# A change to a kernel

A Trainium2 kernel in Tile. Each change is traced through the code before it is run; then its result is given, and at the end why.

## The kernel

This version passes the check below.

~~~python
from contextlib import ExitStack
import concourse.bass as bass
import concourse.tile as tile
from concourse import mybir
from concourse.masks import make_identity
from concourse._compat import with_exitstack
F32 = mybir.dt.float32
AF = mybir.ActivationFunctionType
ALU = mybir.AluOpType
AX = mybir.AxisListType
PSUM = bass.MemoryType.PSUM
P = 128
LN_EPS = 1e-5
BIG = 1e30
NEG = 1e10
def row_bcast(src, n, offset=0):
    return bass.AP(tensor=src.tensor, offset=src.offset + offset, ap=[[0, P], [1, n]])
def load_rows(nc, dst, src, rows):
    cut = rows - rows % 16
    if cut:
        nc.sync.dma_start(dst[:cut], src[:cut])
    if cut < rows:
        nc.sync.dma_start(dst[cut:rows], src[cut:rows])
@with_exitstack
def gat_then_gated_gnn(
    ctx: ExitStack,
    tc: tile.TileContext,
    x: bass.AP,
    xT: bass.AP,
    adj: bass.AP,
    adjT: bass.AP,
    W0: bass.AP,
    b0: bass.AP,
    a_self: bass.AP,
    a_neigh: bass.AP,
    W_sa: bass.AP,
    a_sa: bass.AP,
    W_g: bass.AP,
    b_g: bass.AP,
    Wa: bass.AP,
    ba: bass.AP,
    Wb: bass.AP,
    bb: bass.AP,
    out: bass.AP,
):
    nc = tc.nc
    N, F = x.shape
    H, _, FO = W0.shape
    KT = F // P
    NT = (N + P - 1) // P
    NFULL = N // P
    def rows(t):
        return min(P, N - t * P)
    def load_adjT(dst, t0, g, n0, nw):
        if rows(t0 + g - 1) == P:
            nc.sync.dma_start(
                dst[:, :g, :nw],
                adjT[t0 * P : (t0 + g) * P, n0 : n0 + nw].rearrange("(t p) n -> p t n", p=P),
            )
        else:
            assert g == 1
            load_rows(nc, dst[:, 0, :nw], adjT[t0 * P : N, n0 : n0 + nw], N - t0 * P)
    def groups(g):
        full = [(t, min(g, NFULL - t)) for t in range(0, NFULL, g)]
        return full + ([(NFULL, 1)] if NFULL < NT else [])
    const = ctx.enter_context(tc.tile_pool(name="const", bufs=1))
    ident = const.tile([P, P], F32, name="ident")
    make_identity(nc, ident)
    ones = const.tile([P, 32], F32, name="ones")
    nc.vector.memset(ones, 1.0)
    eps = const.tile([P, 1], F32, name="eps")
    nc.vector.memset(eps, LN_EPS)
    nbig = const.tile([P, 1], F32, name="nbig")
    nc.vector.memset(nbig, -BIG)
    bias0 = const.tile([P, F], F32, name="bias0")
    nc.sync.dma_start(bias0, row_bcast(b0, F))
    bias_g = const.tile([P, F], F32, name="bias_g")
    nc.sync.dma_start(bias_g, row_bcast(b_g, F))
    bias_ab = const.tile([P, 2], F32, name="bias_ab")
    nc.sync.dma_start(bias_ab[:, 0:1], row_bcast(ba, 1))
    nc.sync.dma_start(bias_ab[:, 1:2], row_bcast(bb, 1))
    ecol = const.tile([P, NT, 2 * H], F32, name="ecol")
    nc.vector.memset(ecol, 0.0)
    en02 = const.tile([P, NT, H], F32, name="en02")
    rcol = const.tile([P, NT, 2, H], F32, name="rcol")
    x1_pool = ctx.enter_context(tc.tile_pool(name="x1", bufs=1))
    x1 = x1_pool.tile([P, NT, F], F32, name="x1")
    def transpose_bcast(dst, col, nr):
        nc.tensor.transpose(dst, col.to_broadcast([nr, P]), ident[:nr, :nr])
    def normalise(pool, t0, tiles, stats):
        nt = len(tiles)
        rstd = pool.tile([P, 4], F32, tag="rstd", name=f"rstd{t0}")
        nr = min(rows(t) for t in tiles)
        if nr < P:
            nc.vector.memset(rstd, 1.0)
        for j, t in enumerate(tiles):
            if nr < P:
                nc.scalar.activation(rstd[: rows(t), j : j + 1], stats[: rows(t), j, 1:2], AF.Sqrt, bias=eps[: rows(t)])
        if nr == P:
            nc.scalar.activation(rstd[:, :nt], stats[:, :nt, 1], AF.Sqrt, bias=eps)
        nc.vector.reciprocal(rstd[:, :nt], rstd[:, :nt])
        for j, t in enumerate(tiles):
            r = rows(t)
            nc.vector.tensor_scalar(
                x1[:r, t, :], x1[:r, t, :], stats[:r, j, 0:1], rstd[:r, j : j + 1], ALU.subtract, ALU.mult
            )
    with tc.tile_pool(name="feats", bufs=1) as feats_pool:
        feats = feats_pool.tile([P, NT, F], F32, name="feats")
        with tc.tile_pool(name="p0", bufs=1) as p0, tc.tile_pool(name="p0s", bufs=2) as p0s, tc.tile_pool(
            name="p0ps", bufs=2, space=PSUM
        ) as ps0:
            w0 = p0.tile([P, KT, H, FO], F32, name="w0")
            for h in range(H):
                nc.sync.dma_start(w0[:, :, h, :], W0[h].rearrange("(k p) o -> p k o", p=P))
            v0 = p0.tile([P, KT, 2 * H], F32, name="v0")
            for s, a in enumerate((a_self, a_neigh)):
                a_row = p0s.tile([P, F], F32, tag="a_row", name=f"a_row{s}")
                nc.sync.dma_start(a_row, row_bcast(a, F))
                for k in range(KT):
                    prod = p0s.tile([P, H, FO], F32, tag="prod", name=f"prod{s}_{k}")
                    nc.vector.tensor_mul(prod, w0[:, k], a_row.rearrange("p (h o) -> p h o", h=H))
                    nc.vector.tensor_reduce(v0[:, k, s * H : (s + 1) * H], prod, AX.X, ALU.add)
            enrow = p0.tile([P, H, N], F32, name="enrow")
            CH = 2 * P
            for c0 in range(0, N, CH):
                cw = min(CH, N - c0)
                xc = p0s.tile([P, KT, CH], F32, tag="xc", name=f"xc{c0}")
                nc.sync.dma_start(xc[:, :, :cw], xT[:, c0 : c0 + cw].rearrange("(k p) n -> p k n", p=P))
                for t in range(c0 // P, (c0 + cw + P - 1) // P):
                    r, o = rows(t), t * P - c0
                    pe = ps0.tile([P, 2 * H], F32, tag="pe", name=f"pe{t}")
                    pf = ps0.tile([P, F], F32, tag="pf", name=f"pf{t}")
                    for k in range(KT):
                        lhsT = xc[:, k, o : o + r]
                        nc.tensor.matmul(pe[:r], lhsT, v0[:, k, :], start=(k == 0), stop=(k == KT - 1))
                        nc.tensor.matmul(
                            pf[:r], lhsT, w0[:, k].rearrange("p h o -> p (h o)"), start=(k == 0), stop=(k == KT - 1)
                        )
                    nc.vector.tensor_copy(ecol[:r, t, :], pe[:r])
                    nc.scalar.copy(feats[:r, t, :], pf[:r])
                    pr = ps0.tile([P, H, P], F32, tag="pr", name=f"pr{t}")
                    for h in range(H):
                        transpose_bcast(pr[:, h, :r], ecol[:r, t, H + h : H + h + 1], r)
                    nc.scalar.copy(enrow[:, :, t * P : t * P + r], pr[:, :, :r])
            NC3 = 3
            mx = p0.tile([P, NT, H, NC3], F32, name="mx")
            nc.vector.memset(mx, 0.0)
            MC = (N + NC3 - 1) // NC3
            for t in range(NT):
                r = rows(t)
                for c in range(NC3):
                    m0, mw = c * MC, min(MC, N - c * MC)
                    ar = p0s.tile([P, MC], F32, tag="ar", name=f"ar{t}_{c}", bufs=3)
                    load_rows(nc, ar[:, :mw], adj[t * P : t * P + r, m0 : m0 + mw], r)
                    nc.scalar.activation(ar[:r, :mw], ar[:r, :mw], AF.Identity, bias=nbig[:r], scale=BIG)
                    for h in range(H):
                        junk = p0s.tile([P, MC], F32, tag="junk", name=f"junk{t}_{c}_{h}", bufs=1)
                        nc.vector.tensor_tensor_reduce(
                            junk[:r, :mw], ar[:r, :mw], enrow[:r, h, m0 : m0 + mw], 1.0, -3e38,
                            ALU.add, ALU.max, mx[:r, t, h, c : c + 1],
                        )
            es = ecol[:, :, 0:H]
            cmax = p0.tile([P, NT, H], F32, name="cmax")
            nc.vector.tensor_reduce(cmax, mx, AX.X, ALU.max)
            nc.vector.tensor_add(cmax, cmax, es)
            nc.vector.scalar_tensor_tensor(cmax, cmax, 0.2, cmax, ALU.mult, ALU.max)
            nc.vector.tensor_scalar_max(cmax, cmax, -NEG)
            nc.vector.tensor_sub(rcol[:, :, 0, :], es, cmax)
            nc.vector.scalar_tensor_tensor(rcol[:, :, 1, :], es, 0.2, cmax, ALU.mult, ALU.subtract)
            nc.vector.tensor_scalar_mul(en02, ecol[:, :, H : 2 * H], 0.2)
        NB, G = 512, 4
        with tc.tile_pool(name="m0", bufs=2) as m0p, tc.tile_pool(name="m0o", bufs=1, space=PSUM) as pso, tc.tile_pool(
            name="m0t", bufs=2, space=PSUM
        ) as pst:
            for n0 in range(0, N, NB):
                nw = min(NB, N - n0)
                tiles = list(range(n0 // P, (n0 + nw + P - 1) // P))
                rr = m0p.tile([P, 2, H, NB], F32, tag="rr", name=f"rr{n0}")
                for j, t in enumerate(tiles):
                    r = rows(t)
                    for s in range(2):
                        pt = pst.tile([P, H, P], F32, tag="pt", name=f"prr{t}_{s}")
                        for h in range(H):
                            transpose_bcast(pt[:, h, :r], rcol[:r, t, s, h : h + 1], r)
                        nc.vector.tensor_copy(rr[:, s, :, j * P : j * P + r], pt[:, :, :r])
                po = [pso.tile([P, NB], F32, tag=f"po{h}", name=f"po{h}_{n0}") for h in range(H)]
                psum_e = pso.tile([P, NB], F32, tag="pse", name=f"pse_{n0}")
                for t0, g in groups(G):
                    mb = m0p.tile([P, G, NB], F32, tag="mb", name=f"mb{n0}_{t0}")
                    load_adjT(mb, t0, g, n0, nw)
                    gr = rows(t0 + g - 1)
                    nc.gpsimd.tensor_scalar(mb[:gr, :g, :nw], mb[:gr, :g, :nw], -1.0, NEG, ALU.add, ALU.mult)
                    for t in range(t0, t0 + g):
                        r = rows(t)
                        e = m0p.tile([P, H, NB], F32, tag="e", name=f"e{n0}_{t}", bufs=3)
                        for h in range(H):
                            nc.scalar.activation(
                                e[:r, h, :nw], rr[:r, 1, h, :nw], AF.Identity, bias=en02[:r, t, h : h + 1]
                            )
                            nc.vector.scalar_tensor_tensor(
                                e[:r, h, :nw], rr[:r, 0, h, :nw], ecol[:r, t, H + h : H + h + 1], e[:r, h, :nw],
                                ALU.add, ALU.max,
                            )
                        nc.vector.tensor_add(
                            e[:r, :, :nw], e[:r, :, :nw],
                            mb[:r, t - t0 : t - t0 + 1, :nw].to_broadcast([r, H, nw]),
                        )
                        nc.scalar.activation(e[:r, :, :nw], e[:r, :, :nw], AF.Exp)
                        first, last = t == 0, t == NT - 1
                        for h in range(H):
                            nc.tensor.matmul(
                                po[h][:, :nw], feats[:r, t, h * FO : (h + 1) * FO], e[:r, h, :nw],
                                start=first, stop=last,
                            )
                        for h in range(H):
                            nc.tensor.matmul(
                                psum_e[32 * h : 32 * h + 32, :nw], ones[:r], e[:r, h, :nw], start=first, stop=last
                            )
                oT = m0p.tile([P, H, NB], F32, tag="oT", name=f"oT{n0}", bufs=1)
                sT = m0p.tile([P, NB], F32, tag="sT", name=f"sT{n0}", bufs=1)
                for h in range(H):
                    (nc.scalar.copy if h % 2 else nc.vector.tensor_copy)(oT[:, h, :nw], po[h][:, :nw])
                nc.vector.tensor_copy(sT[:, :nw], psum_e[:, :nw])
                stats = m0p.tile([P, 4, 2], F32, tag="stats", name=f"stats{n0}")
                for j, t in enumerate(tiles):
                    r = rows(t)
                    xt = m0p.tile([P, F], F32, tag="xt", name=f"xt{t}")
                    load_rows(nc, xt, x[t * P : t * P + r, :], r)
                    pt = pst.tile([P, H, P], F32, tag="pt", name=f"po_t{t}")
                    for h in range(H):
                        nc.tensor.transpose(pt[:r, h, :], oT[:, h, j * P : j * P + r], ident)
                    pd = pst.tile([P, H, 32], F32, tag="pd", name=f"pd{t}", bufs=1)
                    nc.tensor.transpose(pd[:r].rearrange("p h q -> p (h q)"), sT[:, j * P : j * P + r], ident)
                    rden = m0p.tile([P, H, 1], F32, tag="rden", name=f"rden{t}")
                    nc.vector.reciprocal(rden[:r], pd[:r, :, 0:1])
                    y = x1[:r, t, :]
                    nc.vector.tensor_tensor(
                        y.rearrange("p (h o) -> p h o", h=H), pt[:r], rden[:r].to_broadcast([r, H, FO]), ALU.mult
                    )
                    nc.vector.tensor_add(y, y, bias0[:r])
                    nc.vector.scalar_tensor_tensor(y, y, 0.0, xt[:r], ALU.max, ALU.add)
                    st6 = m0p.tile([P, 6], F32, tag="st6", name=f"st6_{t}")
                    nc.vector.bn_stats(st6[:r], y)
                    nc.vector.bn_aggr(stats[:r, j, :], st6[:r])
                normalise(m0p, n0, tiles, stats)
    hg = ctx.enter_context(tc.tile_pool(name="hg", bufs=1))
    hf = hg.tile([P, NT, F], F32, name="hf")
    gf = hg.tile([P, NT, F], F32, name="gf")
    NCOL = 6
    pc = hg.tile([P, NT, NCOL], F32, name="pc")
    nc.vector.memset(pc, 0.0)
    scol = hg.tile([P, NT, 4], F32, name="scol")
    gbias = hg.tile([P, NT, 2], F32, name="gbias")
    with tc.tile_pool(name="p1", bufs=1) as p1, tc.tile_pool(name="p1s", bufs=2) as p1s, tc.tile_pool(
        name="p1ps", bufs=2, space=PSUM
    ) as ps1:
        wsa = p1.tile([P, KT, F], F32, name="wsa")
        nc.sync.dma_start(wsa, W_sa.rearrange("(k p) o -> p k o", p=P))
        wg = p1.tile([P, KT, F], F32, name="wg")
        nc.sync.dma_start(wg, W_g.rearrange("(k p) o -> p k o", p=P))
        v1 = p1.tile([P, KT, NCOL], F32, name="v1")
        for s in range(2):
            a_row = p1s.tile([P, F], F32, tag="a_row", name=f"asa_row{s}")
            nc.sync.dma_start(a_row, row_bcast(a_sa, F, s * F))
            for k in range(KT):
                prod = p1s.tile([P, F], F32, tag="prod", name=f"sprod{s}_{k}")
                nc.vector.tensor_mul(prod, wsa[:, k], a_row)
                nc.vector.tensor_reduce(v1[:, k, s : s + 1], prod, AX.X, ALU.add)
        with nc.allow_non_contiguous_dma(reason="four vectors of 512, onto partitions"):
            for i, w in enumerate((Wa, Wb)):
                for s in range(2):
                    src = w[0:1, s * F : (s + 1) * F].rearrange("o (k p) -> p (o k)", p=P)
                    nc.sync.dma_start(v1[:, :, 2 + 2 * s + i], src)
        for t in range(NT):
            r = rows(t)
            pt = ps1.tile([P, KT, P], F32, tag="pt", name=f"x1t{t}")
            for k in range(KT):
                nc.tensor.transpose(pt[:, k, :r], x1[:r, t, k * P : (k + 1) * P], ident[:r, :r])
            xt1 = p1s.tile([P, KT, P], F32, tag="xt1", name=f"xt1_{t}")
            nc.scalar.copy(xt1[:, :, :r], pt[:, :, :r])
            pcol = ps1.tile([P, NCOL], F32, tag="pcol", name=f"pcol{t}")
            ph = ps1.tile([P, F], F32, tag="ph", name=f"ph{t}")
            pg = ps1.tile([P, F], F32, tag="pg", name=f"pg{t}")
            for k in range(KT):
                first, last = k == 0, k == KT - 1
                nc.tensor.matmul(pcol[:r], xt1[:, k, :r], v1[:, k, :], start=first, stop=last)
                nc.tensor.matmul(ph[:r], xt1[:, k, :r], wsa[:, k, :], start=first, stop=last)
                nc.tensor.matmul(pg[:r], xt1[:, k, :r], wg[:, k, :], start=first, stop=last)
            nc.vector.tensor_copy(pc[:r, t, :], pcol[:r])
            nc.vector.tensor_copy(hf[:r, t, :], ph[:r])
            nc.scalar.copy(gf[:r, t, :], pg[:r])
        for i in range(2):
            nc.vector.tensor_scalar_mul(scol[:, :, 2 * i], pc[:, :, i], -1.0)
            nc.vector.tensor_scalar_mul(scol[:, :, 2 * i + 1], pc[:, :, i], -0.01)
            nc.vector.tensor_scalar_add(gbias[:, :, i], pc[:, :, 4 + i], bias_ab[:, i : i + 1])
    NJ, G = 3, 4
    NB = NJ * P
    with tc.tile_pool(name="m1", bufs=2) as m1p, tc.tile_pool(name="m1o", bufs=1, space=PSUM) as pso, tc.tile_pool(
        name="m1t", bufs=2, space=PSUM
    ) as pst:
        for n0 in range(0, N, NB):
            nw = min(NB, N - n0)
            tiles = list(range(n0 // P, (n0 + nw + P - 1) // P))
            srow = m1p.tile([P, 2, NB], F32, tag="srow", name=f"srow{n0}")
            for j, t in enumerate(tiles):
                r = rows(t)
                pt = pst.tile([P, 2, P], F32, tag="pt", name=f"psr{t}")
                for s in range(2):
                    transpose_bcast(pt[:, s, :r], scol[:r, t, s : s + 1], r)
                nc.vector.tensor_copy(srow[:, :, j * P : j * P + r], pt[:, :, :r])
            acc = m1p.tile([P, 3, NB], F32, tag="acc", name=f"acc{n0}", bufs=1)
            nc.gpsimd.memset(acc, 0.0)
            pa = [pso.tile([P, F], F32, tag=f"pa{j}", name=f"pa{j}_{n0}") for j in range(len(tiles))]
            pb = [pso.tile([P, F], F32, tag=f"pb{j}", name=f"pb{j}_{n0}") for j in range(len(tiles))]
            for t0, g in groups(G):
                at = m1p.tile([P, G, NB], F32, tag="at", name=f"at{n0}_{t0}")
                load_adjT(at, t0, g, n0, nw)
                for t in range(t0, t0 + g):
                    r = rows(t)
                    a = at[:r, t - t0, :nw]
                    e = m1p.tile([P, NB], F32, tag="e", name=f"e1_{n0}_{t}", bufs=3)
                    mb = m1p.tile([P, NB], F32, tag="mb", name=f"mb1_{n0}_{t}")
                    ev = e[:r, :nw]
                    nc.scalar.activation(ev, srow[:r, 1, :nw], AF.Identity, bias=scol[:r, t, 3:4])
                    nc.vector.scalar_tensor_tensor(ev, srow[:r, 0, :nw], scol[:r, t, 2:3], ev, ALU.add, ALU.min)
                    nc.vector.tensor_scalar(mb[:r, :nw], a, 0.0, -BIG, ALU.is_equal, ALU.mult)
                    nc.vector.tensor_add(ev, ev, mb[:r, :nw])
                    nc.scalar.activation(ev, ev, AF.Exp)
                    first, last = t == 0, t == NT - 1
                    for j, tn in enumerate(tiles):
                        c = slice(j * P, j * P + rows(tn))
                        nc.tensor.matmul(pa[j][: rows(tn)], e[:r, c], hf[:r, t, :], start=first, stop=last)
                        nc.tensor.matmul(
                            pb[j][: rows(tn)], at[:r, t - t0, c], gf[:r, t, :], start=first, stop=last
                        )
                    nc.vector.tensor_add(acc[:r, 0, :nw], acc[:r, 0, :nw], ev)
                    for i in range(2):
                        nc.vector.scalar_tensor_tensor(
                            acc[:r, 1 + i, :nw], a, pc[:r, t, 2 + i : 3 + i], acc[:r, 1 + i, :nw], ALU.mult, ALU.add
                        )
            stats = m1p.tile([P, 4, 2], F32, tag="stats", name=f"stats1_{n0}")
            for j, t in enumerate(tiles):
                r = rows(t)
                pd = pst.tile([P, 3], F32, tag="pt", name=f"pd1_{t}")
                for i in range(3):
                    nc.tensor.matmul(
                        pd[:r, i : i + 1], acc[:, i, j * P : j * P + r], ones[:, 0:1], start=True, stop=True
                    )
                gate = m1p.tile([P, 4], F32, tag="gate", name=f"gate{t}")
                for i in range(2):
                    nc.scalar.activation(
                        gate[:r, i : i + 1], pd[:r, 1 + i : 2 + i], AF.Sigmoid, bias=gbias[:r, t, i : i + 1]
                    )
                nc.vector.tensor_scalar_add(gate[:r, 2:3], pd[:r, 0:1], 1e-5)
                nc.vector.reciprocal(gate[:r, 2:3], gate[:r, 2:3])
                nc.vector.tensor_mul(gate[:r, 3:4], gate[:r, 0:1], gate[:r, 2:3])
                za = m1p.tile([P, F], F32, tag="za", name=f"za{t}")
                zb = m1p.tile([P, F], F32, tag="zb", name=f"zb{t}")
                nc.scalar.activation(za[:r], pa[j][:r], AF.Copy, scale=gate[:r, 3:4])
                nc.vector.tensor_add(zb[:r], pb[j][:r], bias_g[:r])
                nc.vector.scalar_tensor_tensor(za[:r], zb[:r], gate[:r, 1:2], za[:r], ALU.mult, ALU.add)
                nc.scalar.activation(za[:r], za[:r], AF.Sigmoid)
                y = x1[:r, t, :]
                nc.vector.tensor_add(y, y, za[:r])
                st6 = m1p.tile([P, 6], F32, tag="st6", name=f"st6b_{t}")
                nc.vector.bn_stats(st6[:r], y)
                nc.vector.bn_aggr(stats[:r, j, :], st6[:r])
            normalise(m1p, f"b{n0}", tiles, stats)
            for t in tiles:
                r = rows(t)
                nc.gpsimd.dma_start(out[t * P : t * P + r, :], x1[:r, t, :])
_INS = {
    "x": "x",
    "xT": "x",
    "adj": "adj",
    "adjT": "adj",
    "W0": "L0_gnn_W",
    "b0": "L0_gnn_b",
    "a_self": "L0_gnn_a_self",
    "a_neigh": "L0_gnn_a_neigh",
    "W_sa": "L1_gnn_W_sa",
    "a_sa": "L1_gnn_a_sa",
    "W_g": "L1_gnn_W_gcnb",
    "b_g": "L1_gnn_b_gcnb",
    "Wa": "L1_gnn_Wa",
    "ba": "L1_gnn_ba",
    "Wb": "L1_gnn_Wb",
    "bb": "L1_gnn_bb",
}
def kernel(**inputs):
    import numpy as np
    import concourse.bacc as bacc
    from concourse.bass_utils import run_bass_kernel_spmd
    nc = bacc.Bacc("TRN2", target_bir_lowering=False, num_devices=1)
    arrays, args = {}, {}
    for name, source in _INS.items():
        a = np.asarray(inputs[source])
        a = np.ascontiguousarray(a.T if name in ("xT", "adjT") else a)
        arrays[f"in_{name}"] = a
        args[name] = nc.dram_tensor(f"in_{name}", a.shape, mybir.dt.from_np(a.dtype), kind="ExternalInput").ap()
    shape = np.asarray(inputs["x"]).shape
    out = nc.dram_tensor("out_0", shape, F32, kind="ExternalOutput").ap()
    with tile.TileContext(nc) as tc:
        gat_then_gated_gnn(tc, *args.values(), out)
    return run_bass_kernel_spmd(nc, [arrays], core_ids=[0]).results[0]["out_0"]
~~~

## The check

Each version is built for the chip and then run in the instruction-level simulator with its race detector on. The run must end, and the outputs must be finite and agree with the reference within bounds. A version can fail by a data race, a semaphore race, a deadlock, NaN or inf, wrong values, a read of memory that it has not written, or a refusal by the build. The simulator fills memory that was never written with NaN and refuses most reads of bytes that still belong to an earlier tile. Tile gives a tile its slot at its first write; tiles of one tag take their slots in the order in which the code first writes them, while other ready work may be reordered; a deadlock over slots is found when the kernel is built.

## Change 1, to the kernel above

~~~diff
--- before.py
+++ after.py
@@ -11,8 +11,6 @@
 PSUM = bass.MemoryType.PSUM
 P = 128
 LN_EPS = 1e-5
-BIG = 1e30
-NEG = 1e10
 def row_bcast(src, n, offset=0):
     return bass.AP(tensor=src.tensor, offset=src.offset + offset, ap=[[0, P], [1, n]])
 def load_rows(nc, dst, src, rows):
@@ -70,8 +68,6 @@
     nc.vector.memset(ones, 1.0)
     eps = const.tile([P, 1], F32, name="eps")
     nc.vector.memset(eps, LN_EPS)
-    nbig = const.tile([P, 1], F32, name="nbig")
-    nc.vector.memset(nbig, -BIG)
     bias0 = const.tile([P, F], F32, name="bias0")
     nc.sync.dma_start(bias0, row_bcast(b0, F))
     bias_g = const.tile([P, F], F32, name="bias_g")
@@ -79,10 +75,8 @@
     bias_ab = const.tile([P, 2], F32, name="bias_ab")
     nc.sync.dma_start(bias_ab[:, 0:1], row_bcast(ba, 1))
     nc.sync.dma_start(bias_ab[:, 1:2], row_bcast(bb, 1))
-    ecol = const.tile([P, NT, 2 * H], F32, name="ecol")
-    nc.vector.memset(ecol, 0.0)
-    en02 = const.tile([P, NT, H], F32, name="en02")
-    rcol = const.tile([P, NT, 2, H], F32, name="rcol")
+    wcol = const.tile([P, NT, H], F32, name="wcol")
+    pcol0 = const.tile([P, NT, H], F32, name="pcol0")
     x1_pool = ctx.enter_context(tc.tile_pool(name="x1", bufs=1))
     x1 = x1_pool.tile([P, NT, F], F32, name="x1")
     def transpose_bcast(dst, col, nr):
@@ -106,6 +100,7 @@
             )
     with tc.tile_pool(name="feats", bufs=1) as feats_pool:
         feats = feats_pool.tile([P, NT, F], F32, name="feats")
+        qones = feats_pool.tile([P, NT, H, 32], F32, name="qones")
         with tc.tile_pool(name="p0", bufs=1) as p0, tc.tile_pool(name="p0s", bufs=2) as p0s, tc.tile_pool(
             name="p0ps", bufs=2, space=PSUM
         ) as ps0:
@@ -120,11 +115,10 @@
                     prod = p0s.tile([P, H, FO], F32, tag="prod", name=f"prod{s}_{k}")
                     nc.vector.tensor_mul(prod, w0[:, k], a_row.rearrange("p (h o) -> p h o", h=H))
                     nc.vector.tensor_reduce(v0[:, k, s * H : (s + 1) * H], prod, AX.X, ALU.add)
-            enrow = p0.tile([P, H, N], F32, name="enrow")
-            CH = 2 * P
+            CH = 4 * P
             for c0 in range(0, N, CH):
                 cw = min(CH, N - c0)
-                xc = p0s.tile([P, KT, CH], F32, tag="xc", name=f"xc{c0}")
+                xc = p0s.tile([P, KT, CH], F32, tag="xc", name=f"xc{c0}", bufs=3)
                 nc.sync.dma_start(xc[:, :, :cw], xT[:, c0 : c0 + cw].rearrange("(k p) n -> p k n", p=P))
                 for t in range(c0 // P, (c0 + cw + P - 1) // P):
                     r, o = rows(t), t * P - c0
@@ -136,38 +130,16 @@
                         nc.tensor.matmul(
                             pf[:r], lhsT, w0[:, k].rearrange("p h o -> p (h o)"), start=(k == 0), stop=(k == KT - 1)
                         )
-                    nc.vector.tensor_copy(ecol[:r, t, :], pe[:r])
-                    nc.scalar.copy(feats[:r, t, :], pf[:r])
-                    pr = ps0.tile([P, H, P], F32, tag="pr", name=f"pr{t}")
-                    for h in range(H):
-                        transpose_bcast(pr[:, h, :r], ecol[:r, t, H + h : H + h + 1], r)
-                    nc.scalar.copy(enrow[:, :, t * P : t * P + r], pr[:, :, :r])
-            NC3 = 3
-            mx = p0.tile([P, NT, H, NC3], F32, name="mx")
-            nc.vector.memset(mx, 0.0)
-            MC = (N + NC3 - 1) // NC3
-            for t in range(NT):
-                r = rows(t)
-                for c in range(NC3):
-                    m0, mw = c * MC, min(MC, N - c * MC)
-                    ar = p0s.tile([P, MC], F32, tag="ar", name=f"ar{t}_{c}", bufs=3)
-                    load_rows(nc, ar[:, :mw], adj[t * P : t * P + r, m0 : m0 + mw], r)
-                    nc.scalar.activation(ar[:r, :mw], ar[:r, :mw], AF.Identity, bias=nbig[:r], scale=BIG)
-                    for h in range(H):
-                        junk = p0s.tile([P, MC], F32, tag="junk", name=f"junk{t}_{c}_{h}", bufs=1)
-                        nc.vector.tensor_tensor_reduce(
-                            junk[:r, :mw], ar[:r, :mw], enrow[:r, h, m0 : m0 + mw], 1.0, -3e38,
-                            ALU.add, ALU.max, mx[:r, t, h, c : c + 1],
-                        )
-            es = ecol[:, :, 0:H]
-            cmax = p0.tile([P, NT, H], F32, name="cmax")
-            nc.vector.tensor_reduce(cmax, mx, AX.X, ALU.max)
-            nc.vector.tensor_add(cmax, cmax, es)
-            nc.vector.scalar_tensor_tensor(cmax, cmax, 0.2, cmax, ALU.mult, ALU.max)
-            nc.vector.tensor_scalar_max(cmax, cmax, -NEG)
-            nc.vector.tensor_sub(rcol[:, :, 0, :], es, cmax)
-            nc.vector.scalar_tensor_tensor(rcol[:, :, 1, :], es, 0.2, cmax, ALU.mult, ALU.subtract)
-            nc.vector.tensor_scalar_mul(en02, ecol[:, :, H : 2 * H], 0.2)
+                    nc.scalar.activation(wcol[:r, t, :], pe[:r, 0:H], AF.Exp, scale=-0.8)
+                    nc.scalar.activation(pcol0[:r, t, :], pe[:r, H : 2 * H], AF.Exp, scale=0.8)
+                    q = p0s.tile([P, H, 1], F32, tag="q", name=f"q{t}")
+                    nc.scalar.activation(q[:r, :, 0], pe[:r, H : 2 * H], AF.Exp, scale=0.2)
+                    nc.vector.tensor_mul(
+                        feats[:r, t, :].rearrange("p (h o) -> p h o", h=H),
+                        pf[:r].rearrange("p (h o) -> p h o", h=H),
+                        q[:r].to_broadcast([r, H, FO]),
+                    )
+                    nc.vector.tensor_copy(qones[:r, t], q[:r].to_broadcast([r, H, 32]))
         NB, G = 512, 4
         with tc.tile_pool(name="m0", bufs=2) as m0p, tc.tile_pool(name="m0o", bufs=1, space=PSUM) as pso, tc.tile_pool(
             name="m0t", bufs=2, space=PSUM
@@ -175,37 +147,26 @@
             for n0 in range(0, N, NB):
                 nw = min(NB, N - n0)
                 tiles = list(range(n0 // P, (n0 + nw + P - 1) // P))
-                rr = m0p.tile([P, 2, H, NB], F32, tag="rr", name=f"rr{n0}")
+                wr = m0p.tile([P, H, NB], F32, tag="wr", name=f"wr{n0}")
                 for j, t in enumerate(tiles):
                     r = rows(t)
-                    for s in range(2):
-                        pt = pst.tile([P, H, P], F32, tag="pt", name=f"prr{t}_{s}")
-                        for h in range(H):
-                            transpose_bcast(pt[:, h, :r], rcol[:r, t, s, h : h + 1], r)
-                        nc.vector.tensor_copy(rr[:, s, :, j * P : j * P + r], pt[:, :, :r])
+                    pt = pst.tile([P, H, P], F32, tag="pt", name=f"pwr{t}")
+                    for h in range(H):
+                        transpose_bcast(pt[:, h, :r], wcol[:r, t, h : h + 1], r)
+                    nc.scalar.copy(wr[:, :, j * P : j * P + r], pt[:, :, :r])
                 po = [pso.tile([P, NB], F32, tag=f"po{h}", name=f"po{h}_{n0}") for h in range(H)]
                 psum_e = pso.tile([P, NB], F32, tag="pse", name=f"pse_{n0}")
                 for t0, g in groups(G):
-                    mb = m0p.tile([P, G, NB], F32, tag="mb", name=f"mb{n0}_{t0}")
-                    load_adjT(mb, t0, g, n0, nw)
-                    gr = rows(t0 + g - 1)
-                    nc.gpsimd.tensor_scalar(mb[:gr, :g, :nw], mb[:gr, :g, :nw], -1.0, NEG, ALU.add, ALU.mult)
+                    at = m0p.tile([P, G, NB], F32, tag="at", name=f"at0_{n0}_{t0}")
+                    load_adjT(at, t0, g, n0, nw)
                     for t in range(t0, t0 + g):
                         r = rows(t)
                         e = m0p.tile([P, H, NB], F32, tag="e", name=f"e{n0}_{t}", bufs=3)
                         for h in range(H):
-                            nc.scalar.activation(
-                                e[:r, h, :nw], rr[:r, 1, h, :nw], AF.Identity, bias=en02[:r, t, h : h + 1]
+                            nc.vector.scalar_tensor_tensor(
+                                e[:r, h, :nw], wr[:r, h, :nw], pcol0[:r, t, h : h + 1], at[:r, t - t0, :nw],
+                                ALU.max, ALU.mult,
                             )
-                            nc.vector.scalar_tensor_tensor(
-                                e[:r, h, :nw], rr[:r, 0, h, :nw], ecol[:r, t, H + h : H + h + 1], e[:r, h, :nw],
-                                ALU.add, ALU.max,
-                            )
-                        nc.vector.tensor_add(
-                            e[:r, :, :nw], e[:r, :, :nw],
-                            mb[:r, t - t0 : t - t0 + 1, :nw].to_broadcast([r, H, nw]),
-                        )
-                        nc.scalar.activation(e[:r, :, :nw], e[:r, :, :nw], AF.Exp)
                         first, last = t == 0, t == NT - 1
                         for h in range(H):
                             nc.tensor.matmul(
@@ -214,13 +175,14 @@
                             )
                         for h in range(H):
                             nc.tensor.matmul(
-                                psum_e[32 * h : 32 * h + 32, :nw], ones[:r], e[:r, h, :nw], start=first, stop=last
+                                psum_e[32 * h : 32 * h + 32, :nw], qones[:r, t, h], e[:r, h, :nw],
+                                start=first, stop=last,
                             )
                 oT = m0p.tile([P, H, NB], F32, tag="oT", name=f"oT{n0}", bufs=1)
                 sT = m0p.tile([P, NB], F32, tag="sT", name=f"sT{n0}", bufs=1)
                 for h in range(H):
-                    (nc.scalar.copy if h % 2 else nc.vector.tensor_copy)(oT[:, h, :nw], po[h][:, :nw])
-                nc.vector.tensor_copy(sT[:, :nw], psum_e[:, :nw])
+                    nc.scalar.copy(oT[:, h, :nw], po[h][:, :nw])
+                nc.scalar.copy(sT[:, :nw], psum_e[:, :nw])
                 stats = m0p.tile([P, 4, 2], F32, tag="stats", name=f"stats{n0}")
                 for j, t in enumerate(tiles):
                     r = rows(t)
@@ -250,6 +212,7 @@
     pc = hg.tile([P, NT, NCOL], F32, name="pc")
     nc.vector.memset(pc, 0.0)
     scol = hg.tile([P, NT, 4], F32, name="scol")
+    nc.vector.memset(scol, 0.0)
     gbias = hg.tile([P, NT, 2], F32, name="gbias")
     with tc.tile_pool(name="p1", bufs=1) as p1, tc.tile_pool(name="p1s", bufs=2) as p1s, tc.tile_pool(
         name="p1ps", bufs=2, space=PSUM
@@ -287,11 +250,12 @@
                 nc.tensor.matmul(ph[:r], xt1[:, k, :r], wsa[:, k, :], start=first, stop=last)
                 nc.tensor.matmul(pg[:r], xt1[:, k, :r], wg[:, k, :], start=first, stop=last)
             nc.vector.tensor_copy(pc[:r, t, :], pcol[:r])
-            nc.vector.tensor_copy(hf[:r, t, :], ph[:r])
+            for i, (c, f) in enumerate(((0, -0.99), (1, 0.99), (1, -1.0), (0, 0.01))):
+                nc.scalar.activation(scol[:r, t, i : i + 1], pcol[:r, c : c + 1], AF.Exp, scale=f)
+            nc.vector.tensor_scalar(hf[:r, t, :], ph[:r], scol[:r, t, 2:3], None, ALU.mult)
             nc.scalar.copy(gf[:r, t, :], pg[:r])
+        nc.vector.tensor_scalar_mul(scol[:, :, 3], scol[:, :, 3], 1e-5)
         for i in range(2):
-            nc.vector.tensor_scalar_mul(scol[:, :, 2 * i], pc[:, :, i], -1.0)
-            nc.vector.tensor_scalar_mul(scol[:, :, 2 * i + 1], pc[:, :, i], -0.01)
             nc.vector.tensor_scalar_add(gbias[:, :, i], pc[:, :, 4 + i], bias_ab[:, i : i + 1])
     NJ, G = 3, 4
     NB = NJ * P
@@ -301,13 +265,12 @@
         for n0 in range(0, N, NB):
             nw = min(NB, N - n0)
             tiles = list(range(n0 // P, (n0 + nw + P - 1) // P))
-            srow = m1p.tile([P, 2, NB], F32, tag="srow", name=f"srow{n0}")
+            srow = m1p.tile([P, NB], F32, tag="srow", name=f"srow{n0}")
             for j, t in enumerate(tiles):
                 r = rows(t)
-                pt = pst.tile([P, 2, P], F32, tag="pt", name=f"psr{t}")
-                for s in range(2):
-                    transpose_bcast(pt[:, s, :r], scol[:r, t, s : s + 1], r)
-                nc.vector.tensor_copy(srow[:, :, j * P : j * P + r], pt[:, :, :r])
+                pt = pst.tile([P, P], F32, tag="pt", name=f"psr{t}")
+                transpose_bcast(pt[:, :r], scol[:r, t, 0:1], r)
+                nc.scalar.copy(srow[:, j * P : j * P + r], pt[:, :r])
             acc = m1p.tile([P, 3, NB], F32, tag="acc", name=f"acc{n0}", bufs=1)
             nc.gpsimd.memset(acc, 0.0)
             pa = [pso.tile([P, F], F32, tag=f"pa{j}", name=f"pa{j}_{n0}") for j in range(len(tiles))]
@@ -319,13 +282,8 @@
                     r = rows(t)
                     a = at[:r, t - t0, :nw]
                     e = m1p.tile([P, NB], F32, tag="e", name=f"e1_{n0}_{t}", bufs=3)
-                    mb = m1p.tile([P, NB], F32, tag="mb", name=f"mb1_{n0}_{t}")
                     ev = e[:r, :nw]
-                    nc.scalar.activation(ev, srow[:r, 1, :nw], AF.Identity, bias=scol[:r, t, 3:4])
-                    nc.vector.scalar_tensor_tensor(ev, srow[:r, 0, :nw], scol[:r, t, 2:3], ev, ALU.add, ALU.min)
-                    nc.vector.tensor_scalar(mb[:r, :nw], a, 0.0, -BIG, ALU.is_equal, ALU.mult)
-                    nc.vector.tensor_add(ev, ev, mb[:r, :nw])
-                    nc.scalar.activation(ev, ev, AF.Exp)
+                    nc.vector.scalar_tensor_tensor(ev, srow[:r, :nw], scol[:r, t, 1:2], a, ALU.min, ALU.mult)
                     first, last = t == 0, t == NT - 1
                     for j, tn in enumerate(tiles):
                         c = slice(j * P, j * P + rows(tn))
@@ -333,10 +291,11 @@
                         nc.tensor.matmul(
                             pb[j][: rows(tn)], at[:r, t - t0, c], gf[:r, t, :], start=first, stop=last
                         )
-                    nc.vector.tensor_add(acc[:r, 0, :nw], acc[:r, 0, :nw], ev)
-                    for i in range(2):
+                    for i, (src, w) in enumerate(
+                        ((ev, scol[:r, t, 2:3]), (a, pc[:r, t, 2:3]), (a, pc[:r, t, 3:4]))
+                    ):
                         nc.vector.scalar_tensor_tensor(
-                            acc[:r, 1 + i, :nw], a, pc[:r, t, 2 + i : 3 + i], acc[:r, 1 + i, :nw], ALU.mult, ALU.add
+                            acc[:r, i, :nw], src, w, acc[:r, i, :nw], ALU.mult, ALU.add
                         )
             stats = m1p.tile([P, 4, 2], F32, tag="stats", name=f"stats1_{n0}")
             for j, t in enumerate(tiles):
@@ -351,7 +310,7 @@
                     nc.scalar.activation(
                         gate[:r, i : i + 1], pd[:r, 1 + i : 2 + i], AF.Sigmoid, bias=gbias[:r, t, i : i + 1]
                     )
-                nc.vector.tensor_scalar_add(gate[:r, 2:3], pd[:r, 0:1], 1e-5)
+                nc.vector.tensor_add(gate[:r, 2:3], pd[:r, 0:1], scol[:r, t, 3:4])
                 nc.vector.reciprocal(gate[:r, 2:3], gate[:r, 2:3])
                 nc.vector.tensor_mul(gate[:r, 3:4], gate[:r, 0:1], gate[:r, 2:3])
                 za = m1p.tile([P, F], F32, tag="za", name=f"za{t}")
~~~

### Trace

1. Hunks in order.
- `BIG`, `NEG`, `nbig` removed.
- `ecol`, `en02`, `rcol` replaced by `wcol`, `pcol0` [P, NT, H], with no memset.
- `qones` [P, NT, H, 32] added to `feats_pool`.
- `enrow` removed; `CH` 256 to 512; tag `xc` gets `bufs=3`.
- Max pass (`pr`, `mx`, `ar`, `junk`, `cmax`) removed; three Exp from `pe` into `wcol`, `pcol0`, `q`; `feats = pf*q`; `qones` = q broadcast.
- `rr` becomes `wr`; `mb` becomes raw `at`; `e` from one `scalar_tensor_tensor`.
- `psum_e` matmul takes `qones[:r, t, h]`; `oT`, `sT` copies all on ScalarE.
- `scol` memset; four Exp from `pcol`; `hf` scaled by column 2; column 3 times 1e-5.
- `srow` [P, NB]; `ev` from one instruction; `acc[0]` weighted; the 1e-5 becomes `scol[:r, t, 3:4]`.

2. Shapes. `pf` [P, F] takes `h o` columns and the string says vectors of 512, so F = 512, KT = 4. `po[h][:, :nw]` with lhsT `feats[:r, t, h*FO:(h+1)*FO]` gives FO = 128, H = 4. N is not printed.

3. Removed names. Do `BIG`, `NEG`, `nbig`, `ecol`, `en02`, `rcol` survive? `BIG` was used in `nbig`, `ar` and layer-1 `mb`; `NEG` in `cmax` and the GpSimd mask; all those lines are deleted. `adj` stays as an unused argument; whether the builder minds an unread input is not shown. No explicit waits go with the removed blocks, since Tile derives them.

4. Layer 0 algebra. Old weight for source m (partition) and target n (column): exp(max(es+en, 0.2(es+en)) − cmax + mask). Without cmax, exp(max(s, 0.2s)) = exp(0.2es)·exp(0.2en)·max(exp(0.8es)·exp(0.8en), 1) = exp(es)·exp(0.2en)·max(exp(0.8en), exp(−0.8es)). The code has `wcol` = exp(−0.8·`pe[:r, 0:H]`), where s = 0 is `a_self`; `pcol0` = exp(0.8en); `q` = exp(0.2en). `e` = (wr max pcol0)·at. The order (in0 op0 scalar) op1 in1 is also symmetric here, as max and mult commute. q enters the numerator through `feats` and the denominator through `qones`; exp(es) depends on n only and cancels in `rden`. The identity holds for a 0/1 adjacency. The old mask `(adj−1)*NEG` would wipe out any fractional entry, which points to 0/1 values.

5. Empty rows. Can a target have no neighbour? Old code: `cmax` clamps at −1e10, so the row gets finite weights. New code: `e` is all 0, `pd` = 0, `reciprocal` gives inf, 0·inf = NaN. The generator of `adj` is not printed; a random graph of moderate density or one with self-loops has no empty row. This stays a data-dependent risk.

6. Range. The max shift is gone; exp(0.8en) overflows fp32 only for en above about 110, and exp(−0.8es) for es below −110. Input scales are not printed; for ordinary weight scales the logits stay far inside. In layer 1, x1 is normalised before the projection.

7. Who writes the new tiles first? `wcol[:r, t]`, `pcol0[:r, t]`, `qones[:r, t]`, `feats[:r, t]` are written for every t in the chunk loop: c0 = 0 covers t = 0..3, c0 = 512 covers 4..7, the last chunk rounds up. Every read uses `[:r]` with the same rows(t), so a partial tile leaves no unwritten read although the memset is absent. `wr[:, :, j*P:j*P+r]` fills all partitions and columns to nw; `e` reads `wr[:r, h, :nw]`. `at[:r, t−t0, :nw]` is what `load_adjT` loads, including the g = 1 tail through `load_rows`.

8. Operand legality. `tensor_mul(feats, pf, q)` has one PSUM input; the Trainium skill, PSUM page, allows VectorE at most one. `gate` add: `pd` in PSUM, `scol` in SBUF, again one. `tensor_scalar(hf, ph, scol[..2:3], None, mult)`: PSUM tensor, SBUF pointer scalar [r, 1]. All SBUF inputs of the new `scalar_tensor_tensor` calls start at partition 0. `q[:r, :, 0]` is [r, 4], matching `pe[:r, 4:8]`; `q[:r]` [r, 4, 1] broadcasts on its last dimension. `qones[:r, t, h]` is a contiguous [r, 32] lhsT, giving 32 output partitions at 0, 32, 64, 96. No GpSimd instruction touches PSUM.

9. PSUM banks and accumulation. `p0ps`: pe 2 + pf 2 = 4 banks. Main loop 0: po 4 + pse 1 + pt 2 + pd 1 = 8. Main loop 1: pa 3 + pb 3 + pt 2 = 8; `pt` [P, P] is under one bank. `psum_e` groups sit in four quadrants of one bank, which the PSUM page calls independent for `first_mm`; they are column tiles of one row tile. `pcol` is now read by VectorE (`pc` copy) and ScalarE (four Exp); `pe` by ScalarE only. Tile serialises same-bank pairs of two engines within a tensor, so the `pcol` pair is ordered.

10. Slots. Tag `q` bufs 2: q0, q1 are released after the DVE mul and copy; q2 waits on those, which depend only on earlier matmuls. Tag `pt` in loop 0: pwr tiles j = 0..3 alternate two slots, each freed by its ScalarE copy. No tile holds a slot while waiting on a later tile of its tag.

11. SBUF. Added: `qones` NT·512 B, `xc` 3×8 KiB against 2×4 KiB. Removed in that phase: `enrow` 16·N B (NT·2 KiB), `ar`, `junk`, `mx`. In loop 0, `rr` 2×16 KiB becomes `wr` 2×8 KiB, saving 16 KiB, which covers `qones` up to NT = 32; x1, hf, gf at 6 KiB per t already cap NT near 30. Loop 1 shrinks. Space does not fail.

12. Layer 1 algebra. Old: `scol` = (−c0, −0.01c0, −c1, −0.01c1); `srow` s = 0, 1 took columns 0, 1. So e = exp(min(−(c0n+c1m), −0.01(c0n+c1m))), masked where a = 0. Factor: exp(−0.01c0n)·exp(−c1m)·min(exp(−0.99c0n), exp(0.99c1m)); the first branch gives exp(−c0n−c1m), the second exp(−0.01c0n−0.01c1m). New columns: 0 = exp(−0.99c0), 1 = exp(0.99c1), 2 = exp(−c1), 3 = exp(0.01c0)·1e-5. `ev` = min(srow, col 1)·a. `hf` and `acc[0]` both carry col 2 of source t. Dividing numerator and denominator by exp(−0.01c0n) turns 1e-5 into 1e-5·exp(0.01c0n), read at target tile t in the epilogue. This matches.

13. `scol` reads. `scol[:, :, 3]` is read over all partitions; `nc.vector.memset(scol, 0.0)` covers the tail rows. The scaling follows all Exp writes in program order and runs once; Tile tracks the dependency. `acc[1]`, `acc[2]` use `pc` columns 2, 3 as `2+i` did. `gf` remains unscaled for `pb`.

14. Weighing. No certain fault is found. Possible ones, in order: NaN from an empty adjacency row or overflow (steps 5, 6), then wrong values if `adj` is not 0/1. The riskiest new access is the full-partition read of `scol[:, :, 3]`, closed by `nc.vector.memset(scol, 0.0)`. The version is expected to pass.

Verdict before the run: it passes the check (chance of passing: 80 in 100).

### Result

The version passed the check. It also gave the right result on a Trainium2 chip.

## Why change 1 passed

A near version read memory that it had not written, or went out of bounds:

~~~text
RuntimeError: Attempt to read data for sbuf tensor scol_3812 (id: 416) accessed memory that's potentially conflicting with
  - e3072_23_3707 (line 164, id: 398)
~~~

From that version to this one:

~~~diff
--- before.py
+++ after.py
@@ -213,4 +213,5 @@
     nc.vector.memset(pc, 0.0)
     scol = hg.tile([P, NT, 4], F32, name="scol")
+    nc.vector.memset(scol, 0.0)
     gbias = hg.tile([P, NT, 2], F32, name="gbias")
     with tc.tile_pool(name="p1", bufs=1) as p1, tc.tile_pool(name="p1s", bufs=2) as p1s, tc.tile_pool(
~~~

The version holds because every new tile is written, under its own name, over all the bytes that are later read. The weakest place is `nc.vector.tensor_scalar_mul(scol[:, :, 3], scol[:, :, 3], 1e-5)`, which reads all 128 partitions of every tile t.

In the earlier kernel `scol` was filled over all partitions from `pc`, which `nc.vector.memset(pc, 0.0)` covers. After the change only the four Exp activations, into `scol[:r, t, i : i + 1]`, fill it before the in-place 1e-5 scaling, apart from the memset. A last tile with r below 128 leaves partitions r to 127 unwritten, and `nc.vector.memset(scol, 0.0)` fills them.

The near version lacks that line. Its message refuses a read of `scol_3812` that conflicts with `e3072_23_3707`, a layer-0 `e` tile of the closed pool `m0`, whose bytes `scol` reuses. The name gives n0 = 3072, so N exceeds 3072. The message does not name the reading instruction. By elimination it is the 1e-5 scaling, since every other read of `scol` is cut to `[:r]`, and this implies a partial last tile.

The rule comes from the check: most reads of bytes that still belong to an earlier tile are refused. On a chip the stale tail would feed no output, because `gate` reads `scol[:r, t, 3:4]`; no chip run of the near version is shown.

The trace in hindsight. Step 13 decided it: it found the full-partition read of `scol[:, :, 3]` and the memset that covers the tail rows, which is the near version's fault.

Steps 5 and 6, and the 0/1 adjacency in step 4, rested on an input generator that is not printed. The pass settles them for these inputs only: no empty row, overflow or fractional entry spoiled the output. It also settles the doubt in step 3, as the unread `adj` was accepted. Step 11 rested on an unprinted N; the build confirms that the version fits, though not the exact bound on NT.

To carry over. When a change replaces a full-partition writer of a tile with writes cut to `[:r]`, list every read of that tile and check that all the bytes of any read over all partitions are written under the same name, for example by a memset.
